# A change to a kernel

A Trainium2 kernel in Tile. Each change is traced through the code before it is run; then its result is given, and at the end why.

## The inputs

From the reference program:

~~~python
kernel_name = 'mk_adj_resnorm_d2_adj_128_c1771d'
def setup_inputs(seed: int = 0):
    np.random.seed(seed)
    _w = jnp.asarray
    def _rec_inputs():
        import jax
        import jax.numpy as jnp
        _gk = jax.random.key(seed)
        x = -0.0005207 + 1.001 * jax.random.normal(jax.random.fold_in(_gk, 1), (8, 2048, 128), jnp.float32)
        _a = jax.random.bernoulli(jax.random.fold_in(_gk, 2), 0.00195312, (2048, 2048))
        _a = jnp.logical_or(_a, jnp.swapaxes(_a, -1, -2))
        _a = jnp.logical_or(_a, jnp.eye(2048, dtype=bool))
        _af = _a.astype(jnp.float32)
        _af = _af * jax.random.uniform(jax.random.fold_in(_gk, 3), (2048, 2048), jnp.float32, 0.05, 5.22011)
        adj = _af
        return x, adj
    x, adj = _rec_inputs()
    def _L0_gnn_setup():
        import jax, jax.numpy as jnp
        import numpy as np
        B, N, D, OUT = (8, 2048, 128, 128)
        key = jax.random.key(seed)
        k1, k2, k3, k4, k5, k6 = jax.random.split(key, 6)
        stdv = 1.0 / np.sqrt(OUT)
        inputs = jax.random.normal(k1, (B, N, D), dtype=jnp.float32)
        relation = jax.random.normal(k2, (N, N), dtype=jnp.float32)
        gl = 1.0 / np.sqrt(2 * D + 1)
        g_w = jax.random.uniform(k3, (2 * D + 1,), minval=-gl, maxval=gl, dtype=jnp.float32)
        g_b = jax.random.uniform(k4, (), minval=-gl, maxval=gl, dtype=jnp.float32)
        weight = jax.random.uniform(k5, (D, OUT), minval=-stdv, maxval=stdv, dtype=jnp.float32)
        bias = jax.random.uniform(k6, (OUT,), minval=-stdv, maxval=stdv, dtype=jnp.float32)
        return {'inputs': inputs, 'relation': relation, 'g_w': g_w, 'g_b': g_b, 'weight': weight, 'bias': bias}
    _L0_gnn_all = _L0_gnn_setup()
    _L0_gnn_in = {k: v for k, v in _L0_gnn_all.items() if k in ('g_w', 'g_b', 'weight', 'bias', )}
    del _L0_gnn_all
    def _L1_gnn_setup():
        import jax, jax.numpy as jnp
        import numpy as np
        B, N, F_IN, F_OUT, ORDERS = (32, 2048, 128, 128, 2)
        NUM_MATRICES = 2 * ORDERS + 1
        def _cheb_hops(x0, A, orders):
            hops = []
            x1 = jnp.einsum('bnf,nw->bwf', x0, A)
            hops.append(x1)
            xk_1, xk_2 = (x1, x0)
            for _ in range(2, orders + 1):
                x2 = 2.0 * jnp.einsum('bnf,nw->bwf', xk_1, A) - xk_2
                hops.append(x2)
                xk_1, xk_2 = (x2, xk_1)
            return hops
        key = jax.random.key(seed)
        k1, k2, k3, k4, k5 = jax.random.split(key, 5)
        X = jax.random.normal(k1, (B, N, F_IN), dtype=jnp.float32)
        A1 = jax.random.uniform(k2, (N, N), dtype=jnp.float32) * (2.0 / N)
        A2 = jax.random.uniform(k3, (N, N), dtype=jnp.float32) * (2.0 / N)
        stdv = 1.0 / np.sqrt(F_OUT)
        Theta1 = jax.random.uniform(k4, (F_IN * NUM_MATRICES, F_OUT), dtype=jnp.float32, minval=-stdv, maxval=stdv)
        bias = jax.random.uniform(k5, (F_OUT,), dtype=jnp.float32, minval=-stdv, maxval=stdv)
        return {'X': X, 'A1': A1, 'A2': A2, 'Theta1': Theta1, 'bias': bias}
    _L1_gnn_all = _L1_gnn_setup()
    _L1_gnn_in = {k: v for k, v in _L1_gnn_all.items() if k in ('Theta1', 'bias', )}
    del _L1_gnn_all
    return {
        "x": x,
        "adj": adj,
        "L0_gnn_g_w": _L0_gnn_in["g_w"],
        "L0_gnn_g_b": _L0_gnn_in["g_b"],
        "L0_gnn_weight": _L0_gnn_in["weight"],
        "L0_gnn_bias": _L0_gnn_in["bias"],
        "L1_gnn_Theta1": _L1_gnn_in["Theta1"],
        "L1_gnn_bias": _L1_gnn_in["bias"],
    }
~~~

## The kernel

This version passes the check below. Parts that the changes do not touch are left out, as marked.

~~~python
from contextlib import ExitStack
import concourse.bass as bass
import concourse.tile as tile
from concourse import mybir
from concourse.masks import make_identity
from concourse._compat import with_exitstack
F32 = mybir.dt.float32
I32 = mybir.dt.int32
AF = mybir.ActivationFunctionType
ALU = mybir.AluOpType
AX = mybir.AxisListType
EPS = 1e-5
@with_exitstack
def kernel_body(
    ctx: ExitStack,
    tc: tile.TileContext,
    x: bass.AP,
    adj: bass.AP,
    g_w: bass.AP,
    g_b: bass.AP,
    weight: bass.AP,
    bias0: bass.AP,
# ... lines 23 to 25 left out
):
    nc = tc.nc
    P = 128
    B, N, D = x.shape
    NC = N // P
    HB = B // 2
    BD = B * D
    TW = 32
    NT = N // TW
    QT = P // TW
    ND = 4
    NS = NC - ND
    LT = 14
    LR = LT // 2
    HC = NT // 2 + NC
    NI = NT + HC
    PAD = 40000
    W = 3 * P
    T_ORDER = list(range(6, NC)) + [4, 5]
    NP = LR + NC - LT
    R_ORDER = [0, 1, 4, 5, 6, 2, 7, 8, 9, 10, 3, 11, 12, 13, 14, 15]
    NX = 8
    X_ORDER = list(range(ND, NC)) + list(range(ND))
    X_SLOT = [0, 1, 3, 4, 2, 5]
    assert D == P and B == 8 and NC == 16
    class Tied:
        def __init__(self, engine):
            self.engine = engine
        def __getattr__(self, name):
            f = getattr(self.engine, name)
            return lambda *a, **k: tc.keep_in_program_order(f(*a, **k))
    pe, dve, act = Tied(nc.tensor), Tied(nc.vector), Tied(nc.scalar)
    pool, sp = Tied(nc.gpsimd), Tied(nc.sync)
    y0_d = nc.dram_tensor("y0_d", (N, BD), F32).ap()
    rr_d = [nc.dram_tensor(f"rr_d{c}", (N, 2, P), F32).ap() for c in range(ND, NC)]
    u_d = nc.dram_tensor("u_d", (N, BD), F32).ap()
    y_d = nc.dram_tensor("y_d", (N, BD), F32).ap()
    x1_d = nc.dram_tensor("x1_d", (N, BD), F32).ap()
    const = ctx.enter_context(tc.tile_pool(name="const", bufs=1))
    keep = ctx.enter_context(tc.tile_pool(name="keep", bufs=1))
    small = ctx.enter_context(tc.tile_pool(name="small", bufs=2))
    psum = ctx.enter_context(tc.tile_pool(name="psum", bufs=1, space=bass.MemoryType.PSUM))
    Y = keep.tile([P, NC, B, D], F32, name="Y")
    rc = keep.tile([P, NC * W], F32, name="rc")
    rct = keep.tile([P, NS * W], F32, name="rct")
    at4 = keep.tile([P, 4, N], F32, name="at4")
    ring = keep.tile([P, 6, B, D], F32, name="ring")
    st = keep.tile([P, 4 * BD + 2 * P], F32, name="st")
    trp = keep.tile([P, 3, 4, P], F32, name="trp")
    bank = [psum.tile([P, 512], F32, name=f"bank{n}", tag=f"bank{n}") for n in range(8)]
    spare = trp.rearrange("p n i f -> p (n i) f")[:, 0:B, :]
    def flat(t):
        return t.rearrange("p b f -> p (b f)")
    def by4(t):
        return t.rearrange("p (b f) -> p b f", b=4)
    ident = const.tile([P, P], F32)
    make_identity(nc, ident)
    wr = const.tile([P, 1], F32)
    gb = const.tile([P, 1], F32)
    wx = const.tile([P, D + 2], F32)
    b0row = const.tile([1, 4, D], F32)
    b1bc = const.tile([P, 1, D], F32)
    th = const.tile([P, 5, D], F32)
# ... lines 89 to 94 left out
    def load_later_constants():
        for i in range(4):
            sp.dma_start(out=b0row[:, i, :], in_=bias0[None, :])
        sp.dma_start(out=b1bc[:, 0, :], in_=bias1[None, :].to_broadcast([P, D]))
        sp.dma_start(out=th, in_=theta.rearrange("(m p) f -> p m f", p=P))
    ctx.enter_context(nc.allow_non_contiguous_dma(reason="512-byte rows of a block of 128 columns"))
    epst = const.tile([P, 1], F32)
    dve.memset(epst, EPS)
    ones = const.tile([P, P], F32)
    dve.memset(ones, 1.0)
    e5 = const.tile([1, 5], F32)
    dve.memset(e5, 0.0)
    dve.memset(e5[:, 4:5], 1.0)
    sel = const.tile([P, 8], F32)
    dve.tensor_add(sel, ident[:, 0:8], ident[:, 32:40])
    dve.tensor_add(sel, sel, ident[:, 64:72])
    dve.tensor_add(sel, sel, ident[:, 96:104])
    sel5 = const.tile([P, 4, 5], F32)
    dve.memset(sel5, 0.0)
    for i in range(4):
        dve.tensor_copy(sel5[:, i, i:i + 1], sel[:, 0:1])
        dve.tensor_copy(sel5[:, i, 4:5], sel[:, 1 + i:2 + i])
    numi = const.tile([P, NC], I32)
    pool.iota(numi, pattern=[[P, NC]], base=1, channel_multiplier=1)
    num = const.tile([P, NC], F32)
    dve.tensor_copy(num, numi)
    coli = const.tile([P, NI], I32)
    pool.iota(coli[:, 0:NT], pattern=[[1, NT]], base=0, channel_multiplier=0)
    pool.iota(coli[:, NT:NT + 2 * NC], pattern=[[1, 2 * NC]], base=0, channel_multiplier=0)
    pool.iota(coli[:, NT + 2 * NC:], pattern=[[1, NC]], base=0, channel_multiplier=0)
    col = const.tile([P, NI], F32)
    dve.tensor_copy(col, coli)
    lti = const.tile([P, P], I32)
    pool.iota(lti, pattern=[[1, P]], base=1, channel_multiplier=0)
    lt = const.tile([P, P], F32)
    dve.tensor_copy(lt, lti)
    dve.tensor_scalar(lt, lt, num[:, 0:1], None, op0=ALU.is_gt)
    idx = const.tile([P, NI], I32)
    idr = const.tile([P, NI], I32)
    has = const.tile([P, NI], F32)
    over = const.tile([1, 1], I32)
    si = const.tile([P, NC, 37], F32)
    dve.memset(si, 0.0)
    for h in range(2):
        dve.memset(si[:, :, 32 * h + 4:32 * h + 5], 1.0)
    sraw = const.tile([P, NC, B, 2], F32)
    s1 = const.tile([P, NC, 2, 8], F32)
    dve.memset(s1, 0.0)
    dve.memset(s1[:, :, :, 0:1], 1.0)
    ub = const.tile([37, 4, D], F32)
    mk = st[:, 0:NC * NT].rearrange("p (c t) -> p c t", t=NT)
    mkt = st[:, NC * NT:2 * NC * NT].rearrange("p (c t) -> p c t", t=NT)
    pair = st[:, 2 * NC * NT:2 * NC * NT + 512]
    both = st[:, 2 * NC * NT + 512:2 * NC * NT + 768].rearrange("p (c w) -> p c w", w=NC)
    dve.memset(mkt[:, :, 0:QT * ND], 0.0)
    pool.memset(st[:, 2 * NC * NT + 768:], 0.0)
    am = [rc[:, n * N:(n + 1) * N] for n in range(3)]
    ats = [rct[:, n * N:(n + 1) * N] for n in range(2)]
    ats += [Y[:, n:n + 2].rearrange("p c b f -> p (c b f)") for n in X_ORDER[NX::2]]
    def at_of(c):
        t = at4[:, c] if c < ND else ats[(c - ND) % len(ats)]
        return t.rearrange("p (j i) -> p j i", i=P)
    def x_at(k):
        m = (k + 1) * NX // NC
        return m - 1 if m > k * NX // NC else None
    xin = {}
    zs = {}
    todo = []
    for k in range(NC):
        todo.append(("a", k))
        if x_at(k) is not None:
            todo.append(("x", x_at(k)))
    todo += [("k", 0), ("x", 8), ("s", 12), ("x", 9), ("s", 13), ("x", 10), ("x", 11), ("s", 14), ("x", 12)]
    todo += [("s", 15), ("x", 13), ("x", 14), ("x", 15)] + [("c", c) for c in T_ORDER]
    done = {"a": 0, "x": 0}
    def load_x(c, t):
        sp.dma_start(out=t, in_=x[:, c * P:(c + 1) * P, :].rearrange("b p f -> p b f"))
        return t
    def copies(cs):
        for c in cs:
            sp.dma_start(out=rr_d[c - ND][:, 1, :], in_=adj[:, c * P:(c + 1) * P])
    def load_z(c):
        zs[c] = load_x(c, [ring[:, 3], ring[:, 4], ring[:, 5], spare][(c - 2) % 4])
    def pump():
        while todo:
            what, n = todo[0]
            if what == "a" and n < done["a"] + 3:
                for w in (slice(0, N // 2), slice(N // 2, N)):
                    sp.dma_start(
                        out=am[n % 3][:, w], in_=adj[R_ORDER[n] * P:(R_ORDER[n] + 1) * P, w]
                    )
            elif what == "x" and n < done["x"] + 6:
                c = X_ORDER[n]
                xin[c] = load_x(c, ring[:, X_SLOT[n % 6]])
                if c < ND:
                    zs[c] = xin[c]
            elif what == "k":
                load_later_constants()
            elif what == "s" and done["a"] == NC:
                store_rt(n)
            elif what == "c" and done["a"] == NC:
                copies([n])
            else:
                return
            todo.pop(0)
    turn = [0]
    turns = [6, 7]
    def transposes(srcs):
# ... lines 203 to 206 left out
        return b
    def row_groups(k, gs):
        a, at = am[k % 3], at_of(R_ORDER[k])
        for g in gs:
# ... lines 211 to 224 left out
    def store_rt(c):
        sp.dma_start(out=rr_d[c - ND][:, 0, :].rearrange("(j p) i -> p j i", p=P), in_=at_of(c))
    def x_t(n):
        t = []
        for h in range(2):
            b = transposes([xin[X_ORDER[n]][:, h * HB + i, :] for i in range(4)])
            d = trp[:, (2 * n + h) % 3]
            act.copy(d, b)
            t.append(d)
        done["x"] = n + 1
        return t
    def y_of(n, xt):
        for b in range(0, B, 2):
            py = bank[4 + b // 2 % 2][:, 0:2 * (D + 2)].rearrange("p (i f) -> p i f", i=2)
            for i in range(2):
                pe.matmul(py[:, i, :], xt[b // HB][:, (b + i) % HB, :], wx, start=True, stop=True)
            act.copy(Y[:, X_ORDER[n], b:b + 2, :], py[:, :, 0:D])
            act.copy(sraw[:, X_ORDER[n], b:b + 2, :], py[:, :, D:D + 2])
    def s_rows(c0):
        c4 = slice(c0, c0 + 4)
        act.activation(
            s1[:, c4, :, 1:5], sraw[:, c4, :, 0].rearrange("p c (h i) -> p c h i", h=2),
            AF.Identity, bias=gb,
        )
        for h in range(2):
            act.copy(si[:, c4, 32 * h:32 * h + 4], sraw[:, c4, h * HB:(h + 1) * HB, 1])
    pcs = bank[4:6]
    def half(c, h):
        return Y[:, c, h * HB:(h + 1) * HB, :].rearrange("p b f -> p (b f)")
    def column_sums(c0):
        for h in range(2):
            for j in range(4):
                pe.matmul(
                    pcs[h][32 * j:32 * j + 8], s1[:, c0 + j, h, :], half(c0 + j, h),
                    start=(c0 == 0), stop=(c0 == NC - 4), skip_group_check=True,
                    tile_position=(0, 32 * j),
                )
    LAST = list(range(ND)) + list(range(8, NC)) + list(range(4, 8))
    js_first = [X_ORDER[0]] * 2 + [LAST[0]] * (ND - 2)
    def full_rows(c, accs, js):
        at = at_of(c)
        for j in js:
            for h in range(2):
                pe.matmul(
                    accs[h], at[:, j, :], half(j, h), start=(j == js_first[c]), stop=False,
                    skip_group_check=True,
                )
    par = [1]
    def acc_pair():
        par[0] ^= 1
        return bank[2 * par[0]:2 * par[0] + 2]
    acc0, acc1 = acc_pair(), acc_pair()
# ... lines 277 to 295 left out
    mask_columns(NC - 1)
    def thetas():
        dve.tensor_add(th[:, 4, :], th[:, 2, :], th[:, 4, :])
        dve.tensor_sub(th[:, 2, :], th[:, 0, :], th[:, 4, :])
        dve.tensor_add(th[:, 0, :], th[:, 4, :], th[:, 4, :])
        dve.tensor_add(th[:, 1, :], th[:, 1, :], th[:, 3, :])
    e2 = rc[:, 4608:4608 + 2 * NP * HC].rearrange("p (q l) -> p q l", l=2 * HC)
    NS_ = rc[:, 1536:1536 + NC * NT].rearrange("p (c t) -> p c t", t=NT)
# ... lines 304 to 313 left out
    lists = const.tile([P, 64], F32)
    lists2 = const.tile([P, 64], F32)
    miss = const.tile([P, 3], F32)
# ... lines 317 to 339 left out
    def ranked():
        b = bank[6][:, 0:2 * NT].rearrange("p (r t) -> p r t", r=2)
        pe.matmul(b, lt, sums, start=True, stop=True)
        before = b
        for c in range(LR):
            dve.tensor_add(etr[:, :, c, :], before, mt[:, :, c, :])
            before = etr[:, :, c, :]
        dve.scalar_tensor_tensor(et, et, 64.0, NS_[:, 0:LT, :], op0=ALU.is_le, op1=ALU.mult)
# ... lines 348 to 355 left out
        for to, c in (
            (e2[:, 0:LR, 0:HC], slice(0, LR)), (vm, slice(LT, NC)),
            (e2[:, NP - LR:, HC:], slice(LR, LT)),
        ):
# ... lines 360 to 368 left out
    def split2():
        b = bank[7][:, 0:2 * HC].rearrange("p (c l) -> p c l", l=HC)
        pe.matmul(b, lt, mm, start=True, stop=False, skip_group_check=True)
        pe.matmul(b, ones, ms, start=False, stop=True, skip_group_check=True)
        dve.scalar_tensor_tensor(e2[:, 0:2, HC:], b, 63.5, vm, op0=ALU.is_gt, op1=ALU.mult)
        dve.tensor_sub(e2[:, LR:, 0:HC], vm, e2[:, 0:2, HC:])
    def candidates():
        for g in range(0, LR, 4):
            b = by4(bank[6 + g // 4])
            n = min(4, LR - g)
            for i in range(n):
                for r in range(2):
                    pe.matmul(
                        b[64 * r:64 * r + 64, i, :], et[:, r * LR + g + i, :], ident, start=True,
                        stop=True, skip_group_check=True, tile_position=(0, 64 * r),
                    )
            act.copy(cand[:, g * P:(g + n) * P].rearrange("p (i f) -> p i f", f=P), b[:, 0:n, :])
    def candidates2():
        for g in range(0, NP, 4):
# ... lines 388 to 396 left out
            )
    def round_of(to, of, r):
        dve.max(to[:, 8 * r:8 * r + 8], of)
        if r < 7:
            dve.match_replace(of, to[:, 8 * r:8 * r + 8], of, 0.0)
    def lists_end(part):
        b = bank[6 + part]
        if part == 0:
            lo, hi = 0, NT
            for r in range(2):
                pe.matmul(
                    b[64 * r:64 * r + 64, 0:NT], lists, ident[:, 64 * r:64 * r + 64], start=True,
                    stop=True, skip_group_check=True, tile_position=(0, 64 * r),
                )
        else:
            lo, hi = NT, NI
            for r in range(2):
                pe.matmul(
                    b[64 * r:64 * r + 64, 0:HC], lists2[0:2 * HC],
                    ident[0:2 * HC, r * HC:(r + 1) * HC], start=True, stop=True,
                    skip_group_check=True, tile_position=(0, 64 * r),
                )
        pl = b[:, 0:hi - lo]
        s = slice(lo, hi)
        rown = small.tile([P, NT], F32, name=f"rown{part}", tag="rown")[:, 0:hi - lo]
        dve.tensor_scalar(has[:, s], pl, 0.0, None, op0=ALU.is_gt)
        dve.tensor_scalar(rown, pl, 0.0, float(PAD + 1), op0=ALU.is_equal, op1=ALU.mult)
        dve.scalar_tensor_tensor(rown, pl, -1.0, rown, op0=ALU.add, op1=ALU.add)
        dve.tensor_copy(idx[:, s], rown)
        for a, z, m in ((0, 32, 32), (32, HC, NC)) if part else ((0, NT, NT),):
            dve.scalar_tensor_tensor(
                rown[:, a:z], rown[:, a:z], float(m), col[:, lo + a:lo + z], op0=ALU.mult,
                op1=ALU.add,
            )
        dve.tensor_copy(idr[:, s], rown)
        if part:
            dve.tensor_reduce(miss[:, 2:3], has, AX.X, ALU.add)
            dve.tensor_sub(miss[:, 0:1], miss[:, 0:1], miss[:, 1:2])
            dve.tensor_sub(miss[:, 0:1], miss[:, 0:1], miss[:, 2:3])
    def overflow():
        b = bank[turns[turn[0] % len(turns)]]
        turn[0] += 1
        pe.matmul(
            b[0:1, 0:1], miss[:, 0:1], ones[:, 0:1], start=True, stop=True, skip_group_check=True,
        )
        dve.tensor_scalar(over, b[0:1, 0:1], 0.5, None, op0=ALU.is_gt)
    def gather(to, src, ids, n, rows):
        pool.indirect_dma_start(
            out=to, out_offset=None, in_=src,
            in_offset=bass.IndirectOffsetOnAxis(ap=ids[:, n:n + 1], axis=0),
            bounds_check=rows - 1, oob_is_err=False,
        )
    def columns(c, what):
        if what == "T":
            return [QT * c + t for t in range(QT)]
        return [NT + 2 * c, NT + 2 * c + 1, NT + 2 * NC + c]
    def strided(t, n, step, w):
        return t[:, 0:n * step].rearrange("p (n s) -> p n s", s=step)[:, :, 0:w]
    jobs = [("T", c) for c in T_ORDER] + [("H", c) for c in range(ND, NC)]
    got, kept = [0], [0]
    def staged(k):
        return st[:, k % 4 * BD:]
    def get_job():
        what, c = jobs[got[0]]
        s = staged(got[0])
        got[0] += 1
        for n, i in enumerate(columns(c, what)):
            gather(
                s[:, n * 2 * P:(n + 1) * 2 * P], rr_d[c - ND].rearrange("n m f -> n (m f)"), idx, i,
                N,
            )
    def keep_job():
        what, c = jobs[kept[0]]
        s = staged(kept[0])
        kept[0] += 1
        hc = has[:, columns(c, what)[0]:columns(c, what)[0] + QT]
        for k in range(2):
            to = rc[:, c * W:(c + 1) * W] if k else rct[:, (c - ND) * W:(c - ND + 1) * W]
            of = s[:, k * P:]
            if what == "T":
                dve.tensor_mul(
                    to[:, 0:P].rearrange("p (t f) -> p t f", t=QT), strided(of, QT, 2 * P + TW, TW),
                    hc[:, :, None].to_broadcast([P, QT, TW]),
                )
                continue
            dve.tensor_mul(
                to[:, P:2 * P].rearrange("p (t f) -> p t f", t=2), strided(of, 2, 2 * P + 64, 64),
                hc[:, 0:2, None].to_broadcast([P, 2, 64]),
            )
            i = NT + 2 * NC + c
            dve.tensor_scalar(
                to[:, 2 * P:3 * P], of[:, 4 * P:5 * P], has[:, i:i + 1], None, op0=ALU.mult
            )
    direct = []
    for c in range(ND):
        direct += [(c * W + t * TW, TW, QT * c + t) for t in range(QT)]
        direct += [(c * W + P + t * 64, 64, NT + 2 * c + t) for t in range(2)]
        direct += [(c * W + 2 * P, P, NT + 2 * NC + c)]
    def get_direct(n):
        for at, w, i in direct[:n]:
            gather(
                rc[:, at:at + w], adj.rearrange("n (c f) -> (n c) f", f=w), idr, i, N * (N // w)
            )
        del direct[:n]
    def make_ub():
        cs = [trp[:, h].rearrange("p i f -> p (i f)") for h in range(2)]
        for h in range(2):
            act.copy(cs[h], pcs[h])
        pu = bank[4]
        for h in range(2):
            pe.matmul(
                pu[32 * h:32 * h + 5], e5, b0row.rearrange("p i f -> p (i f)"), start=True,
                stop=False, skip_group_check=True, tile_position=(0, 32 * h),
            )
        for i in range(4):
            s = slice(i * P, (i + 1) * P)
            for h in range(2):
                pe.matmul(
                    pu[32 * h:32 * h + 5, s], sel5[:, i, :], cs[h][:, s], start=False, stop=(i == 3),
                    skip_group_check=True, tile_position=(0, 32 * h),
                )
        for h in range(2):
            act.copy(
                ub[32 * h:32 * h + 5].rearrange("p i f -> p (i f)"), pu[32 * h:32 * h + 5]
            )
    sits = {}
    def si_t(c):
        b = bank[turns[turn[0] % len(turns)]][0:37, 0:P]
        turn[0] += 1
        pe.transpose(b, si[:, c, :], ident)
        sits[c] = small.tile([37, P], F32, name=f"sit{c}", tag="sit")
        act.copy(sits[c], b)
    def rank9(c, accs):
        sit = sits.pop(c)
        for h in range(2):
            pe.matmul(
                accs[h], sit[32 * h:32 * h + 5], ub[32 * h:32 * h + 5].rearrange("p i f -> p (i f)"),
                start=False, stop=(c < ND), skip_group_check=True, tile_position=(32 * h, 0),
            )
    def z_add(accs, xr):
        for h in range(2):
            hs_ = slice(h * HB, (h + 1) * HB)
            dve.tensor_add(xr[:, hs_, :], by4(accs[h]), xr[:, hs_, :])
    def layernorm(z, name):
        s = small.tile([P, 4, B], F32, name=f"s_{name}", tag="s")
        dve.tensor_reduce(s[:, 0], z, AX.X, ALU.add)
        dve.tensor_scalar(s[:, 1], s[:, 0], 1.0 / D, None, op0=ALU.mult)
        dve.tensor_sub(z, z, s[:, 1][:, :, None].to_broadcast([P, B, D]))
        for h in range(2):
            hs_ = slice(h * HB, (h + 1) * HB)
            sq = small.tile([P, HB, D], F32, name=f"sq_{name}_{h}", tag="sq", bufs=1)
            act.activation(sq, z[:, hs_, :], AF.Square)
            dve.tensor_reduce(s[:, 2, hs_], sq, AX.X, ALU.add)
        act.activation(s[:, 3], s[:, 2], AF.Sqrt, bias=epst, scale=1.0 / D)
        rs = small.tile([P, B], F32, name=f"rs_{name}", tag="rs")
        dve.reciprocal(rs, s[:, 3])
        dve.tensor_mul(z, z, rs[:, :, None].to_broadcast([P, B, D]))
    atx = at4.rearrange("p c (k b f) -> p (c k) b f", k=2, b=B)
    x1t = [atx[:, c] for c in range(8)] + [Y[:, c] for c in range(4, 8)]
    for k in range(4):
        x1t.append(rct[:, k * BD:(k + 1) * BD].rearrange("p (b f) -> p b f", b=B))
    def make_u(c, z, xt, u, o=4):
        for h in range(2):
            b = transposes([z[:, h * HB + i, :] for i in range(4)])
            act.copy(xt[:, h * HB:(h + 1) * HB, :], b)
        for h in range(2):
            b = by4(bank[o + h])
            for i in range(HB):
                pe.matmul(b[:, i, :], xt[:, h * HB + i, :], th[:, 0, :], start=True, stop=True)
            act.copy(u[:, h * HB:(h + 1) * HB, :], b)
        act.dma_start(out=u_d[c * P:(c + 1) * P, :], in_=flat(u))
    def rounds2(rs):
        for r in rs:
            round_of(lists2[0:96], cand2[0:96], r)
    def next_job():
        keep_job()
        get_job()
    def lists_at(n):
        if n == 9:
            ranked()
        if n == 10:
            candidates()
            for r in range(8):
                round_of(lists, cand, r)
            dve.tensor_reduce(miss[:, 1:2], both, AX.XY, ALU.add)
            thetas()
        if n == 13:
            lists_end(0)
            get_job()
            get_job()
            encode2()
            get_job()
            get_job()
        if n == 14:
            split2()
        if n == 15:
            candidates2()
    for n in range(NX, NC):
        xt = x_t(n)
        pump()
        y_of(n, xt)
        lists_at(n)
        for c, acc in enumerate((acc0, acc1)):
            full_rows(c, acc, [X_ORDER[n - 1]])
        if n % 4 == 0:
            s_rows(X_ORDER[n - 4])
        if n == 9:
            s_rows(X_ORDER[0])
    s_rows(0)
    for c, acc in enumerate((acc0, acc1)):
        full_rows(c, acc, [X_ORDER[NC - 1]])
    pump()
    assert not todo
    for n in range(NC):
        sp.dma_start(out=y0_d[n * P:(n + 1) * P, :], in_=flat(Y[:, n]))
    load_z(4)
    NG = 12
    G = [flat(Y[:, n]) for n in LAST[:NG]]
    g_at = [0]
    rows_of = {}
    def get_rows(i, c, what, src):
        hi = LT if what == "T" else NC
        for n, q in enumerate(columns(c, what)):
            g = G[g_at[0] % NG]
            g_at[0] += 1
            gather(g, src[0:hi * P, :], idx, q, hi * P)
            rows_of[i, c, what, n] = g
    def listed(i, c, accs, what):
        r = rc[:, c * W:(c + 1) * W] if i else rct[:, (c - ND) * W:(c - ND + 1) * W]
        if what == "T":
            for h in range(2):
                for t in range(QT):
                    pe.matmul(
                        accs[h][TW * t:TW * t + TW], r[:, TW * t:TW * t + TW],
                        rows_of[i, c, "T", t][:, h * 512:(h + 1) * 512], start=False, stop=False,
                        skip_group_check=True, tile_position=(0, TW * t),
                    )
            return
        for h in range(2):
            for t in range(2):
                pe.matmul(
                    accs[h][64 * t:64 * t + 64], r[:, P + 64 * t:P + 64 * t + 64],
                    rows_of[i, c, "H", t][:, h * 512:(h + 1) * 512], start=False, stop=False,
                    skip_group_check=True, tile_position=(0, 64 * t),
                )
        for h in range(2):
            pe.matmul(
                accs[h], r[:, 2 * P:3 * P], rows_of[i, c, "H", 2][:, h * 512:(h + 1) * 512],
                start=False, stop=True, skip_group_check=True,
            )
    def slab(k):
        return st[:, k * BD:(k + 1) * BD].rearrange("p (b f) -> p b f", b=B)
    seven = [ring[:, 0], ring[:, 1], ring[:, 2], spare, ring[:, 5], ring[:, 3], ring[:, 4]]
    homes = [seven[(c + 8) % 12 % 7] for c in range(12)] + [slab(k) for k in range(4)]
    u_of = [ring[:, 2]] * 12 + homes[12:]
    own = {}
    def load_own(i, src, c, t, there=False):
        if not there:
            sp.dma_start(out=flat(t), in_=src[c * P:(c + 1) * P, :])
        r = small.tile([P, P], F32, name=f"rd{i}_{c}", tag="rd", bufs=2)
        sp.dma_start(
            out=r, in_=rr_d[c - ND][c * P:(c + 1) * P, 0, :] if i == 0
            else adj[c * P:(c + 1) * P, c * P:(c + 1) * P],
        )
        own[i, c] = t, r
    def own_rows(i, c, accs, start):
        t, r = own.pop((i, c))
        for h in range(2):
            pe.matmul(
                accs[h], r, t[:, h * HB:(h + 1) * HB, :].rearrange("p b f -> p (b f)"),
                start=start, stop=False, skip_group_check=True,
            )
    def own0(c):
        load_own(0, y0_d, c, Y[:, c] if c < 8 else ring[:, c % 2], c < 8)
    rounds2([0])
    for b in bank[4:6]:
        dve.memset(b, 0.0)
    next_job()
    rounds2([1, 2])
    next_job()
    for c0 in range(0, NC, 4):
        column_sums(c0)
    make_ub()
    load_z(ND + 1)
    rounds2([3, 4])
    next_job()
    si_t(0)
    si_t(1)
    rank9(0, acc0)
    rank9(1, acc1)
    rounds2([5, 6])
    next_job()
    rounds2([7])
    acc2 = bank[4:6]
    full_rows(2, acc2, LAST[:2])
    lists_end(1)
    z_add(acc0, zs[0])
    z_add(acc1, zs[1])
    pool.memset(rc[:, 0:ND * W], 0.0)
    next_job()
    layernorm(zs[0], "0_0")
    full_rows(2, acc2, LAST[2:9])
    next_job()
    next_job()
    make_u(0, zs[0], x1t[0], u_of[0], 0)
    layernorm(zs[1], "0_1")
    full_rows(2, acc2, LAST[9:14])
    next_job()
    make_u(1, zs[1], x1t[1], u_of[1], 0)
    next_job()
    full_rows(2, acc2, LAST[14:])
    si_t(2)
    rank9(2, acc2)
    next_job()
    next_job()
    z_add(acc2, zs[2])
    overflow()
    next_job()
    layernorm(zs[2], "0_2")
    acc3 = bank[2:4]
    full_rows(3, acc3, LAST[:8])
    next_job()
    get_rows(0, ND, "T", y0_d)
    get_rows(0, ND, "H", y0_d)
    next_job()
    own0(ND)
    own0(ND + 1)
    full_rows(3, acc3, LAST[8:])
    next_job()
    get_rows(0, ND + 1, "T", y0_d)
    next_job()
    next_job()
    si_t(3)
    rank9(3, acc3)
    si_t(ND)
    z_add(acc3, zs[3])
    layernorm(zs[3], "0_3")
    for c in range(ND, NC):
        if c > ND:
            if c > ND + 1:
                get_rows(0, c, "T", y0_d)
            get_rows(0, c, "H", y0_d)
        if kept[0] < len(jobs):
            keep_job()
        if c % 2 == 0 and got[0] < len(jobs):
            get_job()
        get_direct(1 if c < 10 else 2 if c < 12 else 3)
        accs = acc_pair()
        own_rows(0, c, accs, True)
        if c + 2 < NC:
            own0(c + 2)
        rank9(c, accs)
        if c + 1 < NC:
            si_t(c + 1)
        listed(0, c, accs, "T")
        listed(0, c, accs, "H")
        z_add(accs, zs[c])
        for n in [c - 2] if c < 14 else [12, 13] if c == 14 else [14]:
            make_u(n, zs[n], x1t[n], u_of[n])
        if c + 2 < NC:
            load_z(c + 2)
        layernorm(zs[c], f"0_{c}")
    def hop(i, src, order, there, between):
        def theta_rows(c, at=None):
            accs = at or acc_pair()
            for h in range(2):
                for b in range(HB):
                    pe.matmul(
                        accs[h][:, b * P:(b + 1) * P], x1t[c][:, h * HB + b, :], th[:, i, :],
                        start=(b == 0), stop=False, skip_group_check=True,
                    )
            return accs
# ... lines 769 to 787 left out
        def begun_half(z, acc, b, h, s):
# ... lines 789 to 795 left out
            sq = small.tile([P, HB, D], F32, name=f"sqh{h}", tag="sq", bufs=1)
# ... lines 797 to 808 left out
        def by_halves(k):
# ... lines 810 to 813 left out
            s = small.tile([P, 4, B], F32, name=f"s_h{c}", tag="s")
# ... lines 815 to 848 left out
        def begin(k, at=None):
            accs.append(theta_rows(order[k], at))
            own_rows(i, order[k], accs[k], False)
            listed(i, order[k], accs[k], "T")
        def rows(k, what):
            if k < NC:
                get_rows(i, order[k], what, src)
        accs = []
# ... lines 857 to 886 left out
    hop(
        1, u_d, list(range(ND, 14)) + list(range(ND)) + [14, 15], range(12, NC),
        lambda: make_u(NC - 1, zs[NC - 1], x1t[NC - 1], u_of[NC - 1]),
    )
    assert kept[0] == len(jobs) and not direct
    homes[4:9] = homes[9:14]
    hop(
        2, y_d, list(range(9, 14)) + list(range(ND)) + [14, 15] + list(range(4, 9)),
        list(range(ND)) + list(range(9, NC)), lambda: None,
    )
    def blocks(name, src, c, tr):
        accs = acc_pair()
        for n in range(NC):
            rows = ring[:, n % 2]
            sp.dma_start(out=flat(rows), in_=src[n * P:(n + 1) * P, :])
            r = small.tile([P, P], F32, name=f"r{name}{c}_{n}", tag="rd", bufs=2)
# ... lines 903 to 956 left out
_INS = [
# ... lines 958 to 960 left out
_OUTS = [((8, 2048, 128), "float32")]
def kernel(**inputs):
# ... lines 963 to 969 left out
    for name in _INS:
        a = _np.atleast_1d(_np.ascontiguousarray(inputs[name]))
        arrays[f"in_{name}_dram"] = a
        args.append(nc.dram_tensor(f"in_{name}_dram", a.shape, _mybir.dt.from_np(a.dtype), kind="ExternalInput").ap())
    for i, (shape, dtype) in enumerate(_OUTS):
        dt = _mybir.dt.from_np(_np.dtype(dtype))
        args.append(nc.dram_tensor(f"out_{i}_dram", shape, dt, kind="ExternalOutput").ap())
# ... lines 977 to 979 left out
    got = tuple(r.results[0][f"out_{i}_dram"] for i in range(len(_OUTS)))
    return got[0]
~~~

## The check

Each version is built for the chip and then run in the instruction-level simulator with its race detector on. The run must end, and the outputs must be finite and agree with the reference within bounds. A version can fail by a data race, a semaphore race, a deadlock, NaN or inf, wrong values, a read of memory that it has not written, or a refusal by the build. The simulator fills memory that was never written with NaN and refuses most reads of bytes that still belong to an earlier tile. Tile gives a tile its slot at its first write; tiles of one tag take their slots in the order in which the code first writes them, while other ready work may be reordered; a deadlock over slots is found when the kernel is built.

## Change 1, to the kernel above

~~~diff
--- before.py
+++ after.py
@@ -33,19 +33,20 @@
     TW = 32
     NT = N // TW
     QT = P // TW
-    ND = 4
+    ND = 3
     NS = NC - ND
     LT = 14
     LR = LT // 2
     HC = NT // 2 + NC
     NI = NT + HC
     PAD = 40000
+    LC = 96
+    R9 = 23
     W = 3 * P
-    T_ORDER = list(range(6, NC)) + [4, 5]
     NP = LR + NC - LT
     R_ORDER = [0, 1, 4, 5, 6, 2, 7, 8, 9, 10, 3, 11, 12, 13, 14, 15]
     NX = 8
-    X_ORDER = list(range(ND, NC)) + list(range(ND))
+    X_ORDER = list(range(4, NC)) + list(range(4))
     X_SLOT = [0, 1, 3, 4, 2, 5]
     assert D == P and B == 8 and NC == 16
     class Tied:
@@ -67,7 +68,7 @@
     psum = ctx.enter_context(tc.tile_pool(name="psum", bufs=1, space=bass.MemoryType.PSUM))
     Y = keep.tile([P, NC, B, D], F32, name="Y")
     rc = keep.tile([P, NC * W], F32, name="rc")
-    rct = keep.tile([P, NS * W], F32, name="rct")
+    rct = keep.tile([P, 12 * W], F32, name="rct")
     at4 = keep.tile([P, 4, N], F32, name="at4")
     ring = keep.tile([P, 6, B, D], F32, name="ring")
     st = keep.tile([P, 4 * BD + 2 * P], F32, name="st")
@@ -102,22 +103,33 @@
     dve.memset(epst, EPS)
     ones = const.tile([P, P], F32)
     dve.memset(ones, 1.0)
-    e5 = const.tile([1, 5], F32)
+    e5 = const.tile([1, 2, 5], F32)
     dve.memset(e5, 0.0)
-    dve.memset(e5[:, 4:5], 1.0)
+    dve.memset(e5[:, 0, 4:5], 1.0)
+    dve.memset(e5[:, 1, 0:1], 1.0)
+    eb = const.tile([37, P - LC], F32)
+    dve.memset(eb, 0.0)
+    for h in range(2):
+        dve.tensor_copy(
+            eb[32 * h:32 * h + 5, R9 + 4 * h:R9 + 4 * h + 5],
+            ident[32 * h:32 * h + 5, 32 * h:32 * h + 5],
+        )
     sel = const.tile([P, 8], F32)
     dve.tensor_add(sel, ident[:, 0:8], ident[:, 32:40])
     dve.tensor_add(sel, sel, ident[:, 64:72])
     dve.tensor_add(sel, sel, ident[:, 96:104])
-    sel5 = const.tile([P, 4, 5], F32)
+    sel5 = const.tile([P, 2, 4, 5], F32)
     dve.memset(sel5, 0.0)
     for i in range(4):
-        dve.tensor_copy(sel5[:, i, i:i + 1], sel[:, 0:1])
-        dve.tensor_copy(sel5[:, i, 4:5], sel[:, 1 + i:2 + i])
+        for h in range(2):
+            dve.tensor_copy(sel5[:, h, i, h + i:h + i + 1], sel[:, 0:1])
+            dve.tensor_copy(sel5[:, h, i, 4 - 4 * h:5 - 4 * h], sel[:, 1 + i:2 + i])
     numi = const.tile([P, NC], I32)
     pool.iota(numi, pattern=[[P, NC]], base=1, channel_multiplier=1)
     num = const.tile([P, NC], F32)
     dve.tensor_copy(num, numi)
+    free = const.tile([P, 1], F32)
+    dve.tensor_scalar(free, num[:, 0:1], float(LC + R9), None, op0=ALU.is_le)
     coli = const.tile([P, NI], I32)
     pool.iota(coli[:, 0:NT], pattern=[[1, NT]], base=0, channel_multiplier=0)
     pool.iota(coli[:, NT:NT + 2 * NC], pattern=[[1, 2 * NC]], base=0, channel_multiplier=0)
@@ -133,10 +145,9 @@
     idr = const.tile([P, NI], I32)
     has = const.tile([P, NI], F32)
     over = const.tile([1, 1], I32)
-    si = const.tile([P, NC, 37], F32)
+    si = const.tile([P, NC, P - LC], F32)
     dve.memset(si, 0.0)
-    for h in range(2):
-        dve.memset(si[:, :, 32 * h + 4:32 * h + 5], 1.0)
+    dve.memset(si[:, :, R9 + 4:R9 + 5], 1.0)
     sraw = const.tile([P, NC, B, 2], F32)
     s1 = const.tile([P, NC, 2, 8], F32)
     dve.memset(s1, 0.0)
@@ -150,9 +161,12 @@
     pool.memset(st[:, 2 * NC * NT + 768:], 0.0)
     am = [rc[:, n * N:(n + 1) * N] for n in range(3)]
     ats = [rct[:, n * N:(n + 1) * N] for n in range(2)]
-    ats += [Y[:, n:n + 2].rearrange("p c b f -> p (c b f)") for n in X_ORDER[NX::2]]
+    ats += [at4[:, 3]] + [Y[:, n:n + 2].rearrange("p c b f -> p (c b f)") for n in X_ORDER[NX::2]]
+    in_turn = [n for n in R_ORDER if n >= ND]
+    def rct_of(c):
+        return at4[:, 3, N - W:] if c == 3 else rct[:, (c - 4) * W:(c - 3) * W]
     def at_of(c):
-        t = at4[:, c] if c < ND else ats[(c - ND) % len(ats)]
+        t = at4[:, c] if c < ND else ats[in_turn.index(c) % len(ats)]
         return t.rearrange("p (j i) -> p j i", i=P)
     def x_at(k):
         m = (k + 1) * NX // NC
@@ -164,8 +178,8 @@
         todo.append(("a", k))
         if x_at(k) is not None:
             todo.append(("x", x_at(k)))
-    todo += [("k", 0), ("x", 8), ("s", 12), ("x", 9), ("s", 13), ("x", 10), ("x", 11), ("s", 14), ("x", 12)]
-    todo += [("s", 15), ("x", 13), ("x", 14), ("x", 15)] + [("c", c) for c in T_ORDER]
+    todo += [("k", 0), ("x", 8), ("s", 13), ("x", 9), ("s", 14), ("x", 10), ("x", 11), ("s", 15), ("x", 12)]
+    todo += [("s", 12), ("x", 13), ("x", 14), ("x", 15)] + [("c", c) for c in range(ND, NC)]
     done = {"a": 0, "x": 0}
     def load_x(c, t):
         sp.dma_start(out=t, in_=x[:, c * P:(c + 1) * P, :].rearrange("b p f -> p b f"))
@@ -174,7 +188,7 @@
         for c in cs:
             sp.dma_start(out=rr_d[c - ND][:, 1, :], in_=adj[:, c * P:(c + 1) * P])
     def load_z(c):
-        zs[c] = load_x(c, [ring[:, 3], ring[:, 4], ring[:, 5], spare][(c - 2) % 4])
+        zs[c] = load_x(c, x1t[c])
     def pump():
         while todo:
             what, n = todo[0]
@@ -186,7 +200,7 @@
             elif what == "x" and n < done["x"] + 6:
                 c = X_ORDER[n]
                 xin[c] = load_x(c, ring[:, X_SLOT[n % 6]])
-                if c < ND:
+                if c < 4:
                     zs[c] = xin[c]
             elif what == "k":
                 load_later_constants()
@@ -247,7 +261,9 @@
             AF.Identity, bias=gb,
         )
         for h in range(2):
-            act.copy(si[:, c4, 32 * h:32 * h + 4], sraw[:, c4, h * HB:(h + 1) * HB, 1])
+            act.copy(
+                si[:, c4, R9 + 5 * h:R9 + 5 * h + 4], sraw[:, c4, h * HB:(h + 1) * HB, 1]
+            )
     pcs = bank[4:6]
     def half(c, h):
         return Y[:, c, h * HB:(h + 1) * HB, :].rearrange("p b f -> p (b f)")
@@ -259,7 +275,7 @@
                     start=(c0 == 0), stop=(c0 == NC - 4), skip_group_check=True,
                     tile_position=(0, 32 * j),
                 )
-    LAST = list(range(ND)) + list(range(8, NC)) + list(range(4, 8))
+    LAST = list(range(ND)) + list(range(12, NC)) + list(range(3, 12))
     js_first = [X_ORDER[0]] * 2 + [LAST[0]] * (ND - 2)
     def full_rows(c, accs, js):
         at = at_of(c)
@@ -418,6 +434,8 @@
                 )
         pl = b[:, 0:hi - lo]
         s = slice(lo, hi)
+        if part:
+            dve.tensor_scalar(pl[:, 2 * NC:], pl[:, 2 * NC:], free, None, op0=ALU.mult)
         rown = small.tile([P, NT], F32, name=f"rown{part}", tag="rown")[:, 0:hi - lo]
         dve.tensor_scalar(has[:, s], pl, 0.0, None, op0=ALU.is_gt)
         dve.tensor_scalar(rown, pl, 0.0, float(PAD + 1), op0=ALU.is_equal, op1=ALU.mult)
@@ -452,7 +470,10 @@
         return [NT + 2 * c, NT + 2 * c + 1, NT + 2 * NC + c]
     def strided(t, n, step, w):
         return t[:, 0:n * step].rearrange("p (n s) -> p n s", s=step)[:, :, 0:w]
-    jobs = [("T", c) for c in T_ORDER] + [("H", c) for c in range(ND, NC)]
+    jobs = [("T", c) for c in range(ND, 11)] + [("H", 3), ("H", 4)]
+    for c in range(11, NC):
+        jobs += [("T", c), ("H", c - 6)]
+    jobs += [("H", c) for c in range(10, NC)]
     got, kept = [0], [0]
     def staged(k):
         return st[:, k % 4 * BD:]
@@ -471,7 +492,7 @@
         kept[0] += 1
         hc = has[:, columns(c, what)[0]:columns(c, what)[0] + QT]
         for k in range(2):
-            to = rc[:, c * W:(c + 1) * W] if k else rct[:, (c - ND) * W:(c - ND + 1) * W]
+            to = rc[:, c * W:(c + 1) * W] if k else rct_of(c)
             of = s[:, k * P:]
             if what == "T":
                 dve.tensor_mul(
@@ -484,14 +505,25 @@
                 hc[:, 0:2, None].to_broadcast([P, 2, 64]),
             )
             i = NT + 2 * NC + c
+            lo = P if k else LC
             dve.tensor_scalar(
-                to[:, 2 * P:3 * P], of[:, 4 * P:5 * P], has[:, i:i + 1], None, op0=ALU.mult
-            )
+                to[0:lo, 2 * P:3 * P], of[0:lo, 4 * P:5 * P], has[0:lo, i:i + 1], None,
+                op0=ALU.mult,
+            )
+            if lo < P:
+                dve.scalar_tensor_tensor(
+                    to[lo:, 2 * P:3 * P], of[lo:, 4 * P:5 * P], has[lo:, i:i + 1],
+                    to[lo:, 2 * P:3 * P], op0=ALU.mult, op1=ALU.add,
+                )
     direct = []
     for c in range(ND):
         direct += [(c * W + t * TW, TW, QT * c + t) for t in range(QT)]
         direct += [(c * W + P + t * 64, 64, NT + 2 * c + t) for t in range(2)]
         direct += [(c * W + 2 * P, P, NT + 2 * NC + c)]
+    def clear(c, rs):
+        dve.tensor_scalar(
+            rc[:, c * W:(c + 1) * W], rs[:, 0:1].to_broadcast([P, W]), 0.0, None, op0=ALU.is_lt
+        )
     def get_direct(n):
         for at, w, i in direct[:n]:
             gather(
@@ -505,14 +537,14 @@
         pu = bank[4]
         for h in range(2):
             pe.matmul(
-                pu[32 * h:32 * h + 5], e5, b0row.rearrange("p i f -> p (i f)"), start=True,
+                pu[32 * h:32 * h + 5], e5[:, h, :], b0row.rearrange("p i f -> p (i f)"), start=True,
                 stop=False, skip_group_check=True, tile_position=(0, 32 * h),
             )
         for i in range(4):
             s = slice(i * P, (i + 1) * P)
             for h in range(2):
                 pe.matmul(
-                    pu[32 * h:32 * h + 5, s], sel5[:, i, :], cs[h][:, s], start=False, stop=(i == 3),
+                    pu[32 * h:32 * h + 5, s], sel5[:, h, i, :], cs[h][:, s], start=False, stop=(i == 3),
                     skip_group_check=True, tile_position=(0, 32 * h),
                 )
         for h in range(2):
@@ -523,15 +555,43 @@
     def si_t(c):
         b = bank[turns[turn[0] % len(turns)]][0:37, 0:P]
         turn[0] += 1
-        pe.transpose(b, si[:, c, :], ident)
+        for h in range(2):
+            pe.matmul(
+                b[32 * h:32 * h + 5], si[:, c, R9 + 4 * h:R9 + 4 * h + 5], ident, start=True,
+                stop=True, skip_group_check=True, tile_position=(0, 32 * h),
+            )
         sits[c] = small.tile([37, P], F32, name=f"sit{c}", tag="sit")
-        act.copy(sits[c], b)
+        for h in range(2):
+            act.copy(sits[c][32 * h:32 * h + 5], b[32 * h:32 * h + 5])
+    def si_rows(c0, n):
+        b = by4(bank[turns[turn[0] % len(turns)]])[LC:]
+        turn[0] += 1
+        for i in range(n):
+            pe.matmul(
+                b[:, i, :], si[:, c0 + i, :], ident, start=True, stop=True, skip_group_check=True,
+                tile_position=(0, LC),
+            )
+        if n == 1:
+            act.copy(rct_of(c0)[LC:, 2 * P:3 * P], b[:, 0, :])
+        else:
+            r = rct.rearrange("p (c w) -> p c w", w=W)
+            act.copy(r[LC:, c0 - 4:c0 - 4 + n, 2 * P:3 * P], b)
+    def ub_rows(gs, o):
+        for h in range(2):
+            pe.matmul(
+                bank[o + h][LC:], eb[32 * h:32 * h + 5],
+                ub[32 * h:32 * h + 5].rearrange("p i f -> p (i f)"), start=True, stop=True,
+                skip_group_check=True, tile_position=(32 * h, LC),
+            )
+        for g in gs:
+            for h in range(2):
+                act.copy(g[LC:, h * 512:(h + 1) * 512], bank[o + h][LC:])
     def rank9(c, accs):
         sit = sits.pop(c)
         for h in range(2):
             pe.matmul(
                 accs[h], sit[32 * h:32 * h + 5], ub[32 * h:32 * h + 5].rearrange("p i f -> p (i f)"),
-                start=False, stop=(c < ND), skip_group_check=True, tile_position=(32 * h, 0),
+                start=False, stop=True, skip_group_check=True, tile_position=(32 * h, 0),
             )
     def z_add(accs, xr):
         for h in range(2):
@@ -551,6 +611,7 @@
         rs = small.tile([P, B], F32, name=f"rs_{name}", tag="rs")
         dve.reciprocal(rs, s[:, 3])
         dve.tensor_mul(z, z, rs[:, :, None].to_broadcast([P, B, D]))
+        return rs
     atx = at4.rearrange("p c (k b f) -> p (c k) b f", k=2, b=B)
     x1t = [atx[:, c] for c in range(8)] + [Y[:, c] for c in range(4, 8)]
     for k in range(4):
@@ -571,33 +632,39 @@
     def next_job():
         keep_job()
         get_job()
-    def lists_at(n):
-        if n == 9:
+    def lists_at(n, step):
+        if (n, step) == (9, 0):
             ranked()
-        if n == 10:
+        if (n, step) == (9, 2):
             candidates()
             for r in range(8):
                 round_of(lists, cand, r)
-            dve.tensor_reduce(miss[:, 1:2], both, AX.XY, ALU.add)
-            thetas()
-        if n == 13:
+        if (n, step) == (12, 1):
             lists_end(0)
             get_job()
             get_job()
             encode2()
+            dve.tensor_reduce(miss[:, 1:2], both, AX.XY, ALU.add)
             get_job()
             get_job()
-        if n == 14:
+            thetas()
+        if (n, step) == (13, 1):
             split2()
-        if n == 15:
+        if (n, step) == (13, 2):
             candidates2()
     for n in range(NX, NC):
         xt = x_t(n)
         pump()
+        lists_at(n, 0)
         y_of(n, xt)
-        lists_at(n)
-        for c, acc in enumerate((acc0, acc1)):
-            full_rows(c, acc, [X_ORDER[n - 1]])
+        lists_at(n, 1)
+        full_rows(0, acc0, [X_ORDER[n - 1]])
+        lists_at(n, 2)
+        full_rows(1, acc1, [X_ORDER[n - 1]])
+        if n == 14:
+            rounds2([0])
+        if n == 15:
+            rounds2([1, 2])
         if n % 4 == 0:
             s_rows(X_ORDER[n - 4])
         if n == 9:
@@ -609,20 +676,24 @@
     assert not todo
     for n in range(NC):
         sp.dma_start(out=y0_d[n * P:(n + 1) * P, :], in_=flat(Y[:, n]))
-    load_z(4)
-    NG = 12
-    G = [flat(Y[:, n]) for n in LAST[:NG]]
-    g_at = [0]
+    G0 = [flat(Y[:, n]) for n in LAST[:7]] + [flat(ring[:, 0]), flat(ring[:, 1]), flat(Y[:, 3])]
+    C0 = [flat(ring[:, 5]), flat(spare)]
+    G1 = [flat(Y[:, n]) for n in list(range(4)) + list(range(8, NC))]
+    g_at = [0, 0]
     rows_of = {}
     def get_rows(i, c, what, src):
         hi = LT if what == "T" else NC
         for n, q in enumerate(columns(c, what)):
-            g = G[g_at[0] % NG]
-            g_at[0] += 1
+            if i == 0 and what == "H" and n == 2:
+                g = C0[c % 2]
+            else:
+                of = G1 if i else G0
+                g = of[g_at[i > 0] % len(of)]
+                g_at[i > 0] += 1
             gather(g, src[0:hi * P, :], idx, q, hi * P)
             rows_of[i, c, what, n] = g
     def listed(i, c, accs, what):
-        r = rc[:, c * W:(c + 1) * W] if i else rct[:, (c - ND) * W:(c - ND + 1) * W]
+        r = rc[:, c * W:(c + 1) * W] if i else rct_of(c)
         if what == "T":
             for h in range(2):
                 for t in range(QT):
@@ -647,7 +718,7 @@
     def slab(k):
         return st[:, k * BD:(k + 1) * BD].rearrange("p (b f) -> p b f", b=B)
     seven = [ring[:, 0], ring[:, 1], ring[:, 2], spare, ring[:, 5], ring[:, 3], ring[:, 4]]
-    homes = [seven[(c + 8) % 12 % 7] for c in range(12)] + [slab(k) for k in range(4)]
+    homes = [seven[(c + 9) % 12 % 7] for c in range(12)] + [slab(k) for k in range(4)]
     u_of = [ring[:, 2]] * 12 + homes[12:]
     own = {}
     def load_own(i, src, c, t, there=False):
@@ -667,18 +738,16 @@
                 start=start, stop=False, skip_group_check=True,
             )
     def own0(c):
-        load_own(0, y0_d, c, Y[:, c] if c < 8 else ring[:, c % 2], c < 8)
-    rounds2([0])
+        load_own(0, y0_d, c, Y[:, c] if c < 12 else ring[:, 3 + c % 2], c < 12)
     for b in bank[4:6]:
         dve.memset(b, 0.0)
     next_job()
-    rounds2([1, 2])
+    rounds2([3])
     next_job()
     for c0 in range(0, NC, 4):
         column_sums(c0)
     make_ub()
-    load_z(ND + 1)
-    rounds2([3, 4])
+    rounds2([4])
     next_job()
     si_t(0)
     si_t(1)
@@ -687,75 +756,73 @@
     rounds2([5, 6])
     next_job()
     rounds2([7])
+    lists_end(1)
+    next_job()
+    next_job()
+    si_rows(3, 1)
+    for c in range(4, NC, 4):
+        si_rows(c, 4)
     acc2 = bank[4:6]
     full_rows(2, acc2, LAST[:2])
-    lists_end(1)
     z_add(acc0, zs[0])
     z_add(acc1, zs[1])
-    pool.memset(rc[:, 0:ND * W], 0.0)
     next_job()
     layernorm(zs[0], "0_0")
+    ub_rows(C0, 0)
     full_rows(2, acc2, LAST[2:9])
-    next_job()
-    next_job()
+    get_rows(0, 3, "T", y0_d)
+    get_rows(0, 3, "H", y0_d)
     make_u(0, zs[0], x1t[0], u_of[0], 0)
     layernorm(zs[1], "0_1")
     full_rows(2, acc2, LAST[9:14])
+    own0(3)
+    own0(4)
     next_job()
     make_u(1, zs[1], x1t[1], u_of[1], 0)
-    next_job()
+    acc3 = acc_pair()
+    own_rows(0, 3, acc3, True)
     full_rows(2, acc2, LAST[14:])
     si_t(2)
     rank9(2, acc2)
-    next_job()
+    get_rows(0, 4, "T", y0_d)
     next_job()
     z_add(acc2, zs[2])
     overflow()
     next_job()
-    layernorm(zs[2], "0_2")
-    acc3 = bank[2:4]
-    full_rows(3, acc3, LAST[:8])
-    next_job()
-    get_rows(0, ND, "T", y0_d)
-    get_rows(0, ND, "H", y0_d)
-    next_job()
-    own0(ND)
-    own0(ND + 1)
-    full_rows(3, acc3, LAST[8:])
-    next_job()
-    get_rows(0, ND + 1, "T", y0_d)
-    next_job()
-    next_job()
-    si_t(3)
-    rank9(3, acc3)
-    si_t(ND)
-    z_add(acc3, zs[3])
-    layernorm(zs[3], "0_3")
+    load_z(4)
+    load_z(5)
+    load_z(6)
     for c in range(ND, NC):
-        if c > ND:
-            if c > ND + 1:
-                get_rows(0, c, "T", y0_d)
+        if c > 4:
+            get_rows(0, c, "T", y0_d)
+        if c > 3:
             get_rows(0, c, "H", y0_d)
-        if kept[0] < len(jobs):
-            keep_job()
-        if c % 2 == 0 and got[0] < len(jobs):
-            get_job()
-        get_direct(1 if c < 10 else 2 if c < 12 else 3)
-        accs = acc_pair()
-        own_rows(0, c, accs, True)
+        k, g = (2, 2) if c < 5 else (2 if c in (7, 8) else 1 if c < 15 else 0, 1 if c < 13 else 0)
+        for n in range(max(k, g)):
+            if n < k:
+                keep_job()
+            if n < g:
+                get_job()
+        get_direct({12: 1, 13: 1, 14: 2, 15: 3}.get(c, 0))
+        if c == 3:
+            accs = acc3
+        else:
+            accs = acc_pair()
+            own_rows(0, c, accs, True)
         if c + 2 < NC:
             own0(c + 2)
-        rank9(c, accs)
-        if c + 1 < NC:
-            si_t(c + 1)
         listed(0, c, accs, "T")
         listed(0, c, accs, "H")
+        if c == 3:
+            layernorm(zs[2], "0_2")
         z_add(accs, zs[c])
-        for n in [c - 2] if c < 14 else [12, 13] if c == 14 else [14]:
+        for n in [c - 2] if 3 < c < 14 else [12, 13] if c == 14 else [14] if c == 15 else []:
             make_u(n, zs[n], x1t[n], u_of[n])
-        if c + 2 < NC:
-            load_z(c + 2)
-        layernorm(zs[c], f"0_{c}")
+        for n in {7: [11, 12], 10: [13], 12: [14], 14: [15]}.get(c, [c + 4] if c < 7 else []):
+            load_z(n)
+        rs = layernorm(zs[c], f"0_{c}")
+        if c in {10: 0, 13: 1, 15: 2}:
+            clear({10: 0, 13: 1, 15: 2}[c], rs)
     def hop(i, src, order, there, between):
         def theta_rows(c, at=None):
             accs = at or acc_pair()
@@ -889,10 +956,10 @@
         lambda: make_u(NC - 1, zs[NC - 1], x1t[NC - 1], u_of[NC - 1]),
     )
     assert kept[0] == len(jobs) and not direct
-    homes[4:9] = homes[9:14]
+    homes[3:8] = homes[8:13]
     hop(
-        2, y_d, list(range(9, 14)) + list(range(ND)) + [14, 15] + list(range(4, 9)),
-        list(range(ND)) + list(range(9, NC)), lambda: None,
+        2, y_d, list(range(8, 14)) + list(range(ND)) + [14, 15] + list(range(3, 8)),
+        list(range(ND)) + list(range(8, NC)), lambda: None,
     )
     def blocks(name, src, c, tr):
         accs = acc_pair()
~~~

### Trace

1. Hunks in order.
- `ND` 4→3 (NS=13, thirteen `rr_d`); new `LC`=96, `R9`=23; `X_ORDER` fixed.
- `rct` fixed at 12*W.
- `e5` [1,2,5], new `eb` [37,32], `sel5` [P,2,4,5], `free`, `si` [P,16,32].
- `ats` gains `at4[:,3]`; `in_turn`, `rct_of`, `at_of`.
- `todo`: stores 13,14,15,12; copies 3..15. `load_z` goes to `x1t[c]`.
- `s_rows` columns; `LAST`; `lists_end` scales PSUM `pl` by `free`.
- `jobs` order; `keep_job` split at partition 96; `clear` replaces a memset.
- `make_ub`, `si_t` as matmuls; new `si_rows`, `ub_rows`; `rank9` stop.
- `lists_at` re-timed; buffers `G0`, `C0`, `G1`; `homes`, `own0`; main sequence; second `hop` order.

2. Semaphores. Tile generates them from access history in program order. The removed `pool.memset(rc[:, 0:ND*W])` and `rank9` for c≥3 carry no hand-written waits. The open questions are therefore counts, legality and buffer contents.

3. Counts. Jobs: 8 T + 2 H + 10 + 6 = 26. Four gets at (12,1). `next_job` calls before the loop: 4, then 2, then 4 = 10; kept 10, got 14. Loop gets: 2+2 and 8 for c=5..12 = 12, total 26. Loop keeps: 2+2, c5,6: 2, c7,8: 4, c9..14: 6 = 16, total 26. `direct` has 21 entries; `get_direct` takes 1+1+2+3 = 7; the remaining 14 depend on `hop`, whose lines are left out.

4. Are H lists ready when first fetched? Jobs: 0..7 = T3..T10, 8=H3, 9=H4, 10=T11, 11=H5, 12=T12, 13=H6, 14=T13, 15=H7, 16=T14, 17=H8, 18=T15, 19=H9, 20..25=H10..H15. The fourth `next_job` gets job 7; `lists_end(1)` follows; the fifth gets job 8. The H columns of `idx` are written first.

5. Is each job kept before `listed`? Before the loop 0..9 are kept, covering c=3,4. c3: 10,11; c4: 12,13; c5: 14; c6: 15 (H7); c7: 16,17; c8: 18,19; c9: 20 (H10); c14: 25. H5 at c3, H6 at c4: each precedes its use. Staging has 4 slabs: got−kept is 4 after each pair; c7 runs keep, get, keep, leaving 3; never above 4.

6. `at_of`. `in_turn` = 4,5,6,7,8,9,10,3,11,...,15; `ats` has 7 entries: rct0, rct1, at4[3], Y12, Y14, Y0, Y2. So 3→rct0, 11→rct1, 12→at4[3], 13→Y12:14, 14→Y14:16, 15→Y0:2. Deferred stores: `("s",13)` is pumped at or before n=8, ahead of `y_of(8)` writing Y12. `("s",14)` follows x9 (needs done x>3), before Y14 at n=10. `("s",15)` follows x11, allowed at done x≥6, before Y0 at n=12. `("s",12)` follows x12 (done≥7), pumped before n=8, long before job 0 is kept into `at4[:,3,N-W:]`. Stores of rows 3..11 sit in the loop over `R_ORDER`, left out.

7. Scratch overlap. `e2` is rc[4608:6144), chunk 12 onward; `NS_` rc[1536:2560), chunks 4..6. T3 now is kept first into rc[1152:1536); T4 into rc[1536:]. Both keeps follow the n loop, so after `encode2` and `candidates2`. `cand2`'s place is left out; `rounds2` runs until the fourth keep (T3..T6, rc up to 2688 and `rct` up to 1152), an overlap the printed lines cannot decide. `both` lies in st[2560:2816), slab 2; its reduce comes after two gets (slabs 0,1) and before the third. `encode2` after the first two gets is the old order.

8. Rank-9 fold. `si` columns: 23..26 half 0, 27 the ones, 28..31 half 1. `si_t` takes 23..27 for h=0 and 27..31 for h=1, so ones come last, then first; `e5[:,0,4]`, `e5[:,1,0]` and `sel5` columns `h+i`, `4-4h` agree. `si_rows` writes rows 96+23..127 = 119..127 and zeros in 96..118. `free` is 1 where p+1≤119, partitions 0..118; rows 119..127 get `pl`=0, index PAD, skipped gather, has=0. The `scalar_tensor_tensor` adds onto `to[96:]`, written by `si_rows` before job 8 is kept: gets 8,9 precede, keep 8 comes at the seventh `next_job`, after `si_rows`. Its stale `of` rows are finite earlier data times 0.

9. `ub_rows`. `eb` h=0 maps ub row k to column 23+k, h=1 to 27+k. Half 0 of C0: rows 119..122 ub0[0..3], 123 ub0[4], rest zero; half 1: 123 ub1[0], 124..127 ub1[1..4]. This matches step 8. Rows 0..95 skipped by the gather hold old finite data: ring5 from x, `spare` from `trp`. ring5 held n=11 (X_SLOT[5]), consumed. Dropped entries raise `miss`, since `has` follows the scaling.

10. Legality. Operand starts 0, 32, 96 match `tile_position`: (32h, 96) with lhsT and rhs at 32h, output at 96. The two `ub_rows` row tiles use banks 0 and 1, separate, after `z_add(acc0)` on bank 0..1 or 2..3, both read already. `si_t` uses column tiles, which the Trainium skill page "PSUM — Partial Sum Buffer" allows in one bank. The `eb` copies start both sides at 32h; the three SBUF operands at `[96:]` share a start. `si_rows` n=4 shapes are [32,4,128]. `sits` copies only written partitions, and `rank9` reads only those.

11. Accumulators. par=1: acc0 banks 0,1; acc1 2,3; acc3 banks 0,1, opened after `make_u(1,…,0)`. c=4 gets 2,3. `make_u` in the loop uses 4,5 after `z_add(acc2)`.

12. G0, ten slots: Y0,Y1,Y2,Y12..15, ring0, ring1, Y3. c3 T: Y0,Y1,Y2,Y12, H: Y13,Y14, after `full_rows(2, LAST[2:9])` covers 2,12..15,3,4. c4 T takes Y15, ring0, ring1, Y3, after `make_u(1)` and `own_rows(0,3)`; zs0=ring0 (n=12), zs1=ring1, zs2=ring3, zs3=ring4. c4 H reuses Y0,Y1 after `listed` c3. Skipped rows hold finite data under zero weights.

13. `load_z` into `x1t`. x1t4,5 = at4[2], loaded after `full_rows(2)` ends. x1t6 = at4[3,0:1024), clear of rct_of(3) at 1664. x1t7 is loaded at c=3 after `listed`. x1t8=Y4 at c=4 after `own_rows`; 9,10 likewise; 11=Y7 at c=7. x1t12 = rct[0:1024) covers chunks 4..6, loaded c=7; 13 to 2048 covers to chunk 9, c=10; 14 to 3072 chunk 11, c=12; 15 to 4096 chunk 14, loaded c=14 after `listed`. `make_u` with z=xt transposes half h before overwriting it. `make_u` c−2 for c=4 covers chunk 2, c=5 chunk 3. `own0(12)` at c=10 uses ring3, free since c=4; own0(14) follows `own_rows(12)`.

14. `clear`. rs>0, so `is_lt 0` writes 0. Direct entries 0,1 (c=12,13) and 2..6 are all chunk 0, cleared at c=10. Chunks 1, 2 are cleared at 13, 15, before `hop` fetches them.

15. Hops. Order 1 is 3..13,0,1,2,14,15; `homes` index (c+9)%12 gives positions 0..11 for 3..11,0,1,2. After `homes[3:8]=homes[8:13]`, chunk 7 takes slab 0, chunk 12's home, processed earlier in hop 2. The second order has 6+3+2+5 = 16. Whether resident homes 8..11,0..2 survive: indices 5,6,0,1,2,3,4, all distinct. The body is left out. SBUF does not grow, since `si` shrinks.

16. Weighing. No printed line gives a certain fault. The riskiest new access is `load_z(15)` over rct chunk 14, closed by its place after `listed(0,14,…)`; next the gather into `C0`, closed by `free`. Possible faults remain in `hop`'s 14 direct fetches, `cand2` and overflow with 9 fewer rows. The forecast is a pass.

Verdict before the run: it passes the check (chance of passing: 66 in 100).

### Result

The version passed the check.

## Why change 1 passed

A near version read memory that it had not written, or went out of bounds:

~~~text
RuntimeError: Attempt to read data for sbuf tensor idx_144 (id: 33) accessed memory that's uninitialized
~~~

From that version to this one:

~~~diff
--- before.py
+++ after.py
@@ -757,6 +757,6 @@
     next_job()
     rounds2([7])
+    lists_end(1)
     next_job()
-    lists_end(1)
     next_job()
     si_rows(3, 1)
~~~

The tightest place is the job queue against `idx`. `jobs` starts with `("T", c) for c in range(ND, 11)`, eight jobs (0..7), then `("H", 3)` as job 8. Four `get_job()` calls at `(12, 1)` fetch jobs 0..3, the four `next_job()` calls up to `rounds2([7])` fetch 4..7, and the fifth fetches job 8. For an H job `columns(3, "H")` gives 70, 71 and 99 (NT=64), and `gather` reads `ids[:, n:n + 1]` from `idx`. Columns 64..111 are written only by `dve.tensor_copy(idx[:, s], rown)` in `lists_end(1)`; `lists_end(0)` writes 0..63.

The rule comes from the code and the check: a read must follow its write in program order, since dependencies are tracked from earlier accesses, and a gather's read of unwritten memory in its index tile, as here, is refused. `lists_end(1)` directly after `rounds2([7])` keeps it right.

The near version put the fifth `next_job()` first, so the gather for job 8 read `idx` before that write. The message names `idx_144` as uninitialized; the column, likely 70, is not named. In the kernel before the change, `T_ORDER` gave twelve T jobs, and only eight jobs were fetched before `lists_end(1)`. The chip: not run.

The trace in hindsight. The forecast was right. Step 4 decided it: the fifth `next_job` gets job 8 after `lists_end(1)`, the order the near version broke.

True but incomplete in step 12: "covers 2,12..15,3,4". `LAST[:2]` is 0,1 and `LAST[2:9]` is 2,12,13,14,15,3,4, so Y0 and Y1 were released by the earlier `full_rows(2, acc2, LAST[:2])`, which the step omitted; the quoted list itself is right. False in step 7: "`e2` is rc[4608:6144)"; with NP=9 and HC=48 it has 2*9*48 = 864 columns, so it is rc[4608:5472). False in step 8: "keep 8 comes at the seventh `next_job`"; the first call keeps job 0, so job 8 is kept at the ninth, which still follows `si_rows`. Neither error changes the verdict.

Steps 3, 6, 7, 14 and 15 rested on left-out lines (`hop`, the loop over `R_ORDER`, `cand2`). For these inputs in the simulator, the result shows that neither the 14 direct fetches nor a possible `cand2` overlap made the check fail; whether the overflow path ran is not shown.

To carry over. When a prefetch queue of indirect gathers is reordered or shortened, number the jobs and count the fetch calls up to the line that writes each part of the index tile; the first job using a part must be fetched after that line.
